# A change to a kernel

A Trainium2 kernel in raw Bass. Each change is traced through the code before it is run; then its result is given, and at the end why.

## The inputs

The reference program's inputs, by name, type and shape:

~~~text
L0_attn_x: float32 [4, 1024, 256]
L0_attn_Wq_down: float32 [256, 1024]
L0_attn_Wk_down: float32 [256, 1024]
L0_attn_Wv_down: float32 [256, 1024]
L0_attn_Wq_up_c: float32 [64, 8]
L0_attn_Wq_up_e: float32 [64, 8]
L0_attn_Wk_up_c: float32 [64, 8]
L0_attn_Wk_up_e: float32 [64, 8]
L0_attn_Wv_up: float32 [64, 16]
L0_attn_Wc: float32 [256, 256]
L0_ffn_router_w: float32 [8, 256]
L0_ffn_router_b: float32 [8]
L0_ffn_temperature: float32 [1]
L0_ffn_wg: float32 [8, 256, 512]
L0_ffn_wp: float32 [8, 256, 512]
L0_ffn_wo: float32 [8, 512, 256]
~~~

## The kernel

This version passes the check below. Parts that the changes do not touch are left out, as marked.

~~~python
import numpy as np
import concourse.bass as bass
from concourse import mybir
from contextlib import ExitStack
from collections import defaultdict
B, T, C, H, L, DH = 4, 1024, 256, 16, 64, 16
# ... lines 7 to 18 stand in the diff
BANKS = (([(7, 0, 512, 0)], 28, 1), ([(7, 512, 1024, 0)], 29, 1), ([(6, 0, 512, 0)], 15, 1),
         ([(4, 512, 640, 0), (6, 512, 896, 128)], 11, 4), ([(5, 0, 512, 0)], 23, 1),
         ([(1, 0, 256, 0), (5, 512, 768, 256)], 18, 4), ([(4, 0, 512, 0)], 8, 1), ([(3, 0, 512, 0)], 24, 1),
         ([(0, 0, 128, 0), (2, 0, 384, 128)], 3, 4))
MAXES = [(p, *bank) for p in range(2) for bank in BANKS]
# ... lines 24 to 30 stand in the diff
        self.bank, self.before, self.left, self.held, self.turn = {}, {}, [None] * 3, [False] * 3, 0
        self.score = {}
    def mark(self, sem, *key):
        self.count[sem] += 1
        self.at[key] = self.count[sem]
    def add(self, *item):
        self.order.append(item)
# ... lines 38 to 51 left out
class Model:
    def __init__(self):
        self.now = dict(P=0, A=0, D=0, G=0)
        self.end, self.s, self.x, self.open = {}, [], [], False
    def run(self, engine, ready, took, *key):
        self.now[engine] = max(self.now[engine], ready) + took
        done = self.now[engine] + LATE
        if key:
            self.end[key] = done
        return done
    def of(self, *key):
        return self.end.get(key, NEVER)
# ... lines 64 to 74 left out
def plan():
    p = Plan()
    add, mark, job, emptied, sjob = p.add, p.mark, p.job, p.emptied, p.sjob
# ... lines 78 to 89 left out
    def spaced(begin, end, n):
        return [begin + (end - begin) * i / n for i in range(n)]
    def router_weights():
        yield lambda: 0, -30000
        add("rw", 0)
        job("rw0")
        emptied("D", "rw0")
        job("rw1")
        emptied("A", "rw1")
        e = t.run("P", 0, 700)
        t.x.append(t.run("D", e, 200, "rw0"))
        t.x.append(t.run("A", e, 590, "rw1"))
        yield lambda: t.of("rw1"), -20000
        add("rw", 1)
        job("rw2")
        emptied("D", "rw2")
        t.x.append(t.run("D", t.run("P", 0, 500), 600))
    def projections():
        for u in range(NU):
            when = spaced(U * (u - 3) + PROJECT, U * (u - 3) + PROJECT + 800, 4) if u > 2 else spaced(-40000 + 15000 * u, -39000 + 15000 * u, 4)
# ... lines 110 to 151 left out
    def values():
        for b in range(B):
            when = spaced(U * (4 * b - 2), U * 4 * b - 1500, 8) if b else spaced(-25000, -24000, 8)
# ... lines 155 to 164 left out
    def maxima():
        for u in range(NU):
            when = spaced(U * (u - 1) - 1500, U * u - 1700, 20) if u else spaced(-10000, -9000, 20)
# ... lines 168 to 213 left out
    def batch_ends():
        for b in range(B - 1):
            when = spaced(U * (4 * b + 4) + 1500, U * (4 * b + 4) + (U * 2 if b < 2 else 3100), 22)
# ... lines 217 to 235 left out
            d = t.run("A", t.run("D", 0, 200), 400)
            yield lambda: d, when[13]
# ... lines 238 to 244 stand in the diff
            add("el", b)
            t.run("D", d, 600, "batch", b)
    def route(hf):
        for r in range(3):
            for part in "abcdefghi":
                add("r", hf, r, part)
                if part in "abgi":
                    mark("act_fn", "fn", hf, r, part)
                if part in "ab":
                    mark("dve_fn", "fv", hf, r, part)
                if part in "dfh":
                    job("r", hf, r, part)
                if part in "egi":
                    emptied("D", "r", hf, r, chr(ord(part) - 1))
                yield 1
        for part in "jklmnopq":
            add("r", hf, 3, part)
            if part == "j":
                mark("act_fn", "fn", hf, 3, part)
                mark("dve_fn", "fv", hf, 3, part)
            if part == "n":
                job("r", hf, 3, part)
# ... lines 267 to 288 stand in the diff
            b = u // 4
            if u >= 14:
# ... lines 291 to 314 left out
    def full(u, n):
# ... lines 316 to 324 left out
    def run(gen):
        for _ in gen:
            pass
# ... lines 328 to 334 stand in the diff
        heads = [(head[0](), head[1], i) for i, (_, head) in enumerate(streams) if head]
        heads = [h for h in heads if h[0] < NEVER]
        if not heads:
            break
        first = min(h[1] for h in heads if h[1] > -50000) if any(h[1] > -50000 for h in heads) else 0
        soon = [(when, i) for ready, when, i in heads if ready <= t.now["P"] + 40 and when <= first + AHEAD]
        i = min(soon)[1] if soon else min(h for h in heads if h[1] <= first + AHEAD)[2]
        streams[i][1] = next(streams[i][0], None)
# ... lines 343 to 349 stand in the diff
            add("cg", n)
            yield 1
        for size in groups:
# ... lines 353 to 358 left out
            for i in range(size):
                add("co", i0 + i, i)
                mark("act_co" if i % 2 else "dve_co", "co", i0 + i)
                if i % 4 == 3:
                    yield 1
# ... lines 364 to 381 stand in the diff
        add("tx", j)
# ... lines 383 to 415 left out
class Queue:
    def __init__(self, e):
        self.e, self.past = e, {}
    def wait_ge(self, sem, value):
# ... lines 420 to 432 stand in the diff
    with ctx:
        def sb(name, shape, dt=f32, c=ctx):
            return c.enter_context(nc.sbuf_tensor(name, shape, dt))
        def sem(name):
            return ctx.enter_context(nc.semaphore(name))
        pe_x, pe_s, pe_pv, pe_up = (sem(n) for n in ("pe_x", "pe_s", "pe_pv", "pe_up"))
        act_x, act_s, act_o, act_part, act_fn, act_ln, act_w, act_relu, act_ca, act_co, act_xh = (
            sem("act_" + n) for n in ("x", "s", "o", "part", "fn", "ln", "w", "relu", "ca", "co", "xh"))
        dve_x, dve_mm, dve_init, dve_we, dve_c, dve_ve, dve_nm, dve_lg, dve_fn, dve_z2, dve_mask, dve_pos, dve_wgt, dve_eid, dve_co, dve_yg, dve_wl, dve_h = (
            sem("dve_" + n) for n in ("x", "mm", "init", "we", "c", "ve", "nm", "lg", "fn", "z2", "mask", "pos",
                                      "wgt", "eid", "co", "yg", "wl", "h"))
# ... lines 444 to 451 stand in the diff
        X = ctx.enter_context(nc.psum_tensor("X", [128, 3, 512], f32))
        CST = sb("CST", [128, 3, 128])
        ident, upper, ones = (CST[:, i, :] for i in range(3))
        x1 = sb("x1", [128, 32, 256])
        wgt = sb("wgt", [128, 2, 32])
        posi = sb("posi", [128, 2, 32], i32)
# ... lines 458 to 473 stand in the diff
        lnr = [sb(f"lnr{i}", [128, 24]) for i in range(4)]
        yn1 = sb("yn1", [128, 2048])
        WC = sb("WC", [128, 2, C + E])
# ... lines 477 to 484 left out
        zt = sb("zt", [128, C])
# ... lines 486 to 506 left out
        P = sb("P", [128, 2, 3, 2, 512], c=att)
# ... lines 508 to 512 left out
        WH, WL = sb("WH", [128, 3, 2 * FF]), sb("WL", [128, 3, 2 * FF])
        xg, xh, xl = sb("xg", [128, 3, C]), sb("xh", [128, 2, 2, 128]), sb("xl", [128, 2, 2, 128])
        hh, hT = sb("hh", [128, 2, FF]), sb("hT", [128, 2, 4, 128])
        yt = ot[:, :].rearrange("p (a c) -> p a c", a=2)
        yg = yn1[:, :].rearrange("p (a s c) -> p a s c", a=4, s=2)
# ... lines 518 to 534 left out
            return *STEPS[n], 512 - width(n), width(n)
# ... lines 536 to 542 stand in the diff
            Q = [r[:, 0:ni] for r in rs]
# ... lines 544 to 549 stand in the diff
            return (2 * j + n) % 3
        block = ctx.enter_context(nc.Block())
        @block.sync
        def _(e):
            q = Queue(e)
            xTv = xT.rearrange("(k p) t -> p k t", p=128)
            e.dma_start(CST[:, :, :], cst[:, 0:3, :]).then_inc(d_cst, 16)
            e.dma_start(BMF[:, :, :], cst[:, 3:7, :]).then_inc(d_cst, 16)
            q.wait_ge(dve_init, 1)
            for i, w in enumerate((wup_q, wup_k, wup_v)):
                for a in range(2):
                    e.dma_start(UP[64 * a:64 * a + 64, i, 16 * a:16 * a + 16], w).then_inc(d_w[i], 16)
                e.dma_start(WD[i][:, :, :], wdT[i].rearrange("(j p) c -> p j c", p=128)).then_inc(d_w[i], 16)
            e.dma_start(XT[0][:, :, :], xTv[:, :, 0:T]).then_inc(d_xt[0], 16)
            e.dma_start(RP[:, :, :], rope).then_inc(d_c, 16)
            e.dma_start(WC[:, :, 0:C], wc.rearrange("(k p) n -> p k n", p=128)).then_inc(d_c, 16)
            e.dma_start(RW[:, :, :], rwT.rearrange("(k p) n -> p k n", p=128)).then_inc(d_c, 16)
            e.dma_start(RBT[:, 0:E], rb.partition_broadcast(128)).then_inc(d_c, 16)
            e.dma_start(RBT[:, E:E + 1], temp.partition_broadcast(128)).then_inc(d_c, 16)
# ... lines 569 to 578 left out
            for kind, *a in order:
                if kind == "pj" and a[2] == 1:
# ... lines 581 to 586 left out
                    for row in range(16, 128, 32):
                        e.dma_start(tr[row:row + 8, ch, :], tq[row + 8:row + 16, ch, :]).then_inc(d_sw[ch], 16)
                        e.dma_start(tr[row + 8:row + 16, ch, :], tq[row:row + 8, ch, :]).then_inc(d_sw[ch], 16)
# ... lines 590 to 612 left out
                elif kind == "pj" and a[1:] == [1, 2] and a[0] % 4 == 3:
                    b = a[0] // 4
                    e.dma_start(x1[:, 8 * b:8 * b + 8, :], x[b * T:(b + 1) * T, :].rearrange("(i p) c -> p i c", p=128)).then_inc(d_x, 16)
                elif kind == "pj" and a[1:] == [1, 2] and a[0] % 4 == 1 and a[0] // 4 < B - 1:
                    b = a[0] // 4 + 1
                    if b >= 2:
                        q.wait_ge(pe_s, scored("pj", 4 * (b - 2) + 3, 1))
# ... lines 620 to 628 stand in the diff
                    q.wait_ge(pe_s, scored("pj", 15, 1))
# ... lines 630 to 639 left out
                elif kind == "moe":
                    q.wait_ge(pe_pv, 192)
                    q.wait_ge(pe_x, at["x", "ot", 15, 1])
                    for i in range(22, 24):
                        src, w = ((wg, FF), (wp, FF), (wo, C))[i % 3]
                        e.dma_start(W[:, i * 1024:i * 1024 + 1024].rearrange("p (k f) -> p k f", f=w),
# ... lines 646 to 661 stand in the diff
                        q.wait_ge(act_co, at["co", n])
# ... lines 663 to 667 left out
        def _(e):
            q = Queue(e)
            q.wait_ge(d_cst, 32)
            for kind, *a in order:
# ... lines 672 to 729 left out
                elif kind == "m":
# ... lines 731 to 734 left out
                    for h in range(2):
                        b = claim(q, "m", u, n, h)
                        rows, both = slice(64 * h, 64 * h + 48), slice(64 * h, 64 * h + 64)
# ... lines 738 to 750 left out
                elif kind == "s":
# ... lines 752 to 758 left out
                    for h in range(2):
                        rows = slice(64 * h, 64 * h + 50)
# ... lines 761 to 804 left out
                elif kind == "r":
                    hf, r, step = a
                    nb, ni, i0, l, l4, R, Q, Z, Z2 = route_views(hf)
# ... lines 808 to 819 left out
                    elif step == "n":
# ... lines 821 to 825 left out
                        e.matmul(b[:, w:2 * w], ones, m, start=True, stop=True).then_inc(pe_x, 1)
# ... lines 827 to 833 left out
                elif kind == "up":
# ... lines 835 to 839 left out
                    for n in range(2):
# ... lines 841 to 845 left out
                        parts = [(kt, l, r) for kt in range(2) for l, r in ((xh, WH), (xh, WL), (xl, WH))]
# ... lines 847 to 850 left out
                elif kind == "th":
# ... lines 852 to 855 left out
                        t = e.transpose(b[:, kt * 128:kt * 128 + 128], hh[:, j % 2, kt * 128:kt * 128 + 128], ident)
# ... lines 857 to 868 stand in the diff
                    t.then_inc(pe_x, 1)
        @block.scalar
        def _(e):
            q = Queue(e)
            e.preload_act_table_set("natural_log_exp_and_others")
            for kind, *a in order:
# ... lines 875 to 881 left out
                elif kind == "pj":
                    u, ch, phase = a
                    cs = slice(ch * 512, ch * 512 + 512)
                    if phase == 1:
                        q.wait_ge(pe_s, scored("pj", u, ch))
                        if u:
                            q.wait_ge(pool_rope, at["B", u - 1, ch])
                        e.copy(tq[:, ch, :], half("pj", u, ch)[:, 0, :]).then_inc(act_s, 1)
                    elif phase == 3:
                        q.wait_ge(pool_rope, at["C", u, ch])
# ... lines 892 to 940 left out
                elif kind == "r":
                    hf, r, step = a
                    nb, ni, i0, l, l4, R, Q, Z, Z2 = route_views(hf)
                    if step in "abj":
                        q.wait_ge(dve_fn, at["fv", hf, r, step])
                    elif step in "gi":
                        q.wait_ge(dve_x, at["f", "r", hf, r, chr(ord(step) - 1)])
# ... lines 948 to 956 left out
                elif kind == "tx":
# ... lines 958 to 960 left out
                        q.wait_ge(pe_up, 2 * (j - 1))
# ... lines 962 to 973 stand in the diff
                elif kind == "up":
# ... lines 975 to 979 left out
                elif kind == "dn":
# ... lines 981 to 991 stand in the diff
                    e.activation(yg[:, n % 4, 0, :], yg[:, n % 4, 0, :], ACT.Identity, scale=wgt[:, 0, n:n + 1]).then_inc(act_ca, 1)
# ... lines 993 to 999 left out
        def _(e):
            q = Queue(e)
            chained = 0
            def link(t):
                nonlocal chained
                chained += 1
                t.then_inc(dve_c, 1)
            def linked():
                q.wait_ge(dve_c, chained)
            def red(out, in_, op):
                linked()
                link(e.tensor_reduce(out, in_, AX, op))
            def tt(out, in0, in1, op):
                linked()
                link(e.tensor_tensor(out, in0, in1, op))
            def ts(out, in0, s1, op0):
                linked()
                link(e.tensor_scalar(out, in0, s1, None, op0))
# ... lines 1018 to 1025 left out
            for kind, *a in order:
# ... lines 1027 to 1110 left out
                elif kind == "rs0":
# ... lines 1112 to 1115 left out
                    if k > 1:
                        q.wait_ge(dve_nm, k - 1)
                        if k <= 5:
                            q.wait_ge(pool_nrm, 8 * (k - 1))
# ... lines 1120 to 1124 left out
                elif kind == "rs1":
# ... lines 1126 to 1135 left out
                    e.scalar_tensor_tensor(out=nm, in0=mv[:, 0:n, 0], scalar=-1.0, in1=r, op0=ALU.mult, op1=ALU.mult).then_inc(dve_nm, 1)
                elif kind == "el":
# ... lines 1138 to 1142 left out
                    link(e.scalar_tensor_tensor(out=d, in0=d, scalar=RBT[:, E + 1:E + 2], in1=RBT[:, 0:E].unsqueeze(1).to_broadcast([128, 8, E]),
                                                op0=ALU.mult, op1=ALU.add))
                elif kind == "r":
# ... lines 1146 to 1154 stand in the diff
                        tt(hot, gates, bcast_e(best, ni), ALU.is_equal)
                        tt(R[4], hot, rev, ALU.mult)
                        red(Q[3], R[4], ALU.max)
                        tt(hot, R[4], bcast_e(Q[3], ni), ALU.is_equal)
                    if step in "aj" and r:
                        q.wait_ge(act_fn, at["fn", hf, r - 1, "i"])
                        if step == "j":
                            linked()
                            e.tensor_tensor(l4, l4, over_i(Z2v[1]), ALU.subtract).then_inc(dve_fn, 1)
                        else:
                            tt(l4, l4, over_i(Z2v[1]), ALU.subtract)
                    if step == "a":
                        red(Q[0], l, ALU.max)
                        linked()
                        e.tensor_tensor(l, l, bcast_e(Q[0], ni), ALU.subtract).then_inc(dve_fn, 1)
# ... lines 1170 to 1172 left out
                    elif step == "c":
# ... lines 1174 to 1176 left out
                        e.tensor_reduce(Z2v[0], l.rearrange("p (b i) e -> p b e i", b=nb), AX, ALU.max).then_inc(dve_z2, 1)
                    elif step == "e":
                        q.wait_ge(pe_x, at["x", "r", hf, r, "d"])
                        e.tensor_reduce(cmx[0:nb * E, :], bank("r", hf, r, "d")[0:nb * E, 0:128], AX, ALU.max).then_inc(dve_x, 1)
                        q.wait_ge(dve_x, at["f", "r", hf, r, "d"])
                        e.tensor_scalar(dgm[0:nb * E, 0:nb * E], CST[0:nb * E, 0, 0:nb * E], cmx[0:nb * E, :], None, ALU.mult).then_inc(dve_mask, 1)
                    elif step == "g":
                        q.wait_ge(pe_x, at["x", "r", hf, r, "f"])
                        e.tensor_tensor(l4, l4, over_i(bank("r", hf, r, "f")[:, 0:nb * E].rearrange("p (b e) -> p b e", b=nb)),
                                        ALU.subtract).then_inc(dve_x, 1)
# ... lines 1187 to 1190 left out
                    elif step == "k":
# ... lines 1192 to 1197 left out
                        q.wait_ge(pool_init, 3)
# ... lines 1199 to 1203 left out
                    elif step == "m":
# ... lines 1205 to 1210 left out
                        e.tensor_tensor(wgt[:, 1, i0:i0 + ni], Q[5], Q[1], ALU.mult).then_inc(dve_wgt, 1)
                        e.tensor_tensor(R[3], R[1], R[2], ALU.add).then_inc(dve_mask, 1)
                    elif step == "o":
# ... lines 1214 to 1217 left out
                        link(e.tensor_tensor_scan(F4, ones[:, 0:1].to_broadcast([128, w]), tot, 0.0, ALU.mult, ALU.add))
                        tt(F5, F4, tot, ALU.subtract)
# ... lines 1220 to 1238 stand in the diff
                        f5 = R[5].rearrange("p a b -> p (a b)").rearrange("p (e i) -> p i e", e=E)
                        for s_ in range(2):
                            tt(R[6], R[1 + s_], f5, ALU.mult)
# ... lines 1242 to 1252 stand in the diff
                    j, = a
                    v = bank("tx", j)[:, 0:256].rearrange("p (k t) -> p k t", k=2)
                    q.wait_ge(act_xh, j + 1)
# ... lines 1256 to 1267 stand in the diff
                elif kind == "up":
                    j, = a
                    q.wait_ge(pe_up, 2 * j + 2)
                    q.wait_ge(act_relu, j + 1)
                    e.tensor_tensor(hh[:, j % 2, :], hh[:, j % 2, :], S[j % 2][:, 1, :], ALU.mult).then_inc(dve_h, 1)
                elif kind == "th":
                    j, = a
                    q.wait_ge(pe_x, at["x", "th", j])
                    if j >= 2:
# ... lines 1277 to 1283 stand in the diff
                    q.wait_ge(act_ca, n + 1)
                    linked()
                    link(e.scalar_tensor_tensor(out=z, in0=z, scalar=2.0, in1=yg[:, s, 0, :], op0=ALU.mult, op1=ALU.add))
# ... lines 1287 to 1293 left out
                elif kind == "co":
                    n, i = a
                    if i % 2 == 0:
                        q.wait_ge(dve_nm, 5 + (n >= 24))
                        e.tensor_scalar(x1[:, n, :], x1[:, n, :], lnr[1][:, i:i + 1], lnr[3][:, i:i + 1], ALU.mult, ALU.add).then_inc(dve_co, 1)
        @block.gpsimd
        def _(e):
# ... lines 1301 to 1308 stand in the diff
                    cs = slice(ch * 512, ch * 512 + 512)
                    if phase == 2:
# ... lines 1311 to 1314 left out
                        e.tensor_tensor(t1[:, ch, :], tq[:, ch, :], RP[:, 0, cs], ALU.mult).then_inc(pool_rope, 1)
                        q.wait_ge(d_sw[ch], 128 * (u + 1))
                        e.tensor_tensor(tr[:, ch, :], tr[:, ch, :], RP[:, 1, cs], ALU.mult).then_inc(pool_rope, 1)
                        q.wait_ge(pool_rope, at["B", u, ch])
                        e.tensor_tensor(t1[:, ch, :], t1[:, ch, :], tr[:, ch, :], ALU.add).then_inc(pool_rope, 1)
                    elif phase == 3:
                        q.wait_ge(act_part, at["h", u, ch])
                        e.tensor_tensor(pl[:, cs].bitcast(f32r), t1[:, ch, :], ph[:, cs], ALU.subtract).then_inc(pool_rope, 1)
                elif kind == "s":
                    u, n, pr = a
                    if n in EDGE:
                        g = 12 * u + n
                        q.wait_ge(act_s, scored("s", u, n, pr))
                        e.affine_select(P[:, pr, g % 3, :, 0:128], P[:, pr, g % 3, :, 0:128], pattern=[[0, 2], [1, 128]],
                                        compare_op=ALU.is_ge, fill=zero, base=0, channel_multiplier=-1).then_inc(pool_tri, 1)
                elif kind == "en":
                    b, i = a
                    q.wait_ge(dve_nm, b + 1)
                    z = x1[:, b * 8 + i, :]
# ... lines 1334 to 1371 stand in the diff
    import concourse.bacc as bacc
    from concourse.bass_utils import run_bass_kernel_spmd
# ... lines 1374 to 1379 left out
    cst = np.stack([np.eye(128), np.where(p[:, None] < p[None, :], 1.0, 0.0), np.ones((128, 128)), *sel, *later], 1).astype(np.float32)
# ... lines 1381 to 1383 left out
    rope = np.zeros((16, 2, T), np.float32)
# ... lines 1385 to 1389 left out
    rope = c(np.tile(np.repeat(rope[perm], 2, 0), (4, 1, 1)))
    x = a["L0_attn_x"].reshape(N, C)
    wdT = np.stack([a[f"L0_attn_W{n}_down"].T for n in "qkv"])
    arrays = {
# ... lines 1394 to 1397 left out
        "rwT": c(a["L0_ffn_router_w"].T), "rb": c(a["L0_ffn_router_b"]), "temp": c(a["L0_ffn_temperature"]),
        "wg": c(a["L0_ffn_wg"]), "wp": c(a["L0_ffn_wp"]), "wo": c(a["L0_ffn_wo"]),
    }
# ... lines 1401 to 1408 stand in the diff
    return r.results[0]["out"].reshape(_OUT[0])
~~~

## The check

Each version is built for the chip and then run in the instruction-level simulator with its race detector on. The run must end, and the outputs must be finite and agree with the reference within bounds. A version can fail by a data race, a semaphore race, a deadlock, NaN or inf, wrong values, a read of memory that it has not written, or a refusal by the build. The simulator fills memory that was never written with NaN and refuses most reads of bytes that still belong to an earlier tile.

## Change 1, to the kernel above

~~~diff
--- before.py
+++ after.py
@@ -7,12 +7,11 @@
 N = B * T
 E, FF = 8, 512
 NU = 16
-GB = ((0, 1, 2), (3,))
-GI = tuple(len(g) * T // 128 for g in GB)
-HT = tuple(2 * n + E - 1 for n in GI)
-HM = max(HT)
-TILES = [(hf, i) for hf in range(2) for i in range(HT[hf])]
-NT = len(TILES)
+NB = T // 128
+REG = N + 128
+ZERO = E * REG
+TA, TB, NT = 2 * (B - 1) * NB - E + 1, 2 * (B - 1) * NB + E - 1, 2 * B * NB + E - 1
+TC = NT - TA
 WSZ = 2 * FF * 2 + 4 * C
 STEPS = [(q, kb) for q in range(2) for kb in range(4 * q + 4)]
 ROWS = (0, 2, 4, 6, 1, 5, 3, 7)
@@ -24,7 +23,8 @@
 EDGE = [n for n, (q, kb) in enumerate(STEPS) if kb >= 4 * q]
 NEVER, LATE, U, AHEAD, PAIR = 1 << 60, 200, 4608, 3000, 0.55
 SWAP, PROJECT = 4000, 100
-ROUTED = 3 * 9 + 8 + GI[0] + 1
+ROUTED = 3 * 9 + 8
+FILLS = 128
 class Plan:
     def __init__(self):
         self.order, self.at, self.count = [], {}, defaultdict(int)
@@ -238,7 +238,7 @@
             add("rs1", "e", b, 8)
             d = t.run("D", d, 1600)
             for i in range(8):
-                yield lambda: d, when[14 + i]
+                yield lambda: d if free() else NEVER, when[14 + i]
                 add("en", b, i)
                 t.run("G", d, 560)
             yield lambda: d, when[21]
@@ -267,22 +267,30 @@
             if part == "o":
                 emptied("D", "r", hf, 3, "n")
             yield 1
-        for i in range(8 * GB[hf][0], 8 * GB[hf][0] + GI[hf]):
+        for part in {B - 2: "s", B - 1: "tu"}.get(hf, ""):
+            add("r", hf, 3, part)
+            if part == "u":
+                add("rows")
+            yield 1
+        for i in range(NB * hf, NB * hf + NB):
             add("sc", hf, i)
             yield 1
-    def clear_rows():
-        rows = [(hf, h) for hf in range(2) for h in range(HT[hf])]
-        for (hf, h), when in zip(rows, spaced(U, U * 11, len(rows))):
+    def rows():
+        for i, when in enumerate(spaced(U, U * 12, FILLS)):
             yield lambda: 0 if stage[0] else NEVER, when
-            add("z", hf, h)
-        t.end["z",] = 0
-    def first_route():
-        when = spaced(U * 13.07, U * 14.785, 60)
-        parts, done = route(0), 0
-        for i in range(ROUTED):
-            yield lambda: max(done, t.of("z"), t.of("batch", 2)), when[min(i, 59)]
+            add("z", i)
+    def free():
+        return 8 <= stage[0] % 24 < 15 or stage[0] == 24 * NU - 1
+    def routes():
+        for b in range(B - 1):
+            start = U * (4 * b + 4) + (U * 2 + 1500 if b < 2 else 4900)
+            parts, done = route(b), 0
+            when = spaced(start, start + (U * 2 if b < 2 else U * 1.6), ROUTED + (b == B - 2)) + spaced(start + U * 1.6, start + U * 2.4, NB)
+            for i in range(ROUTED + (b == B - 2) + NB):
+                yield lambda: max(done, t.of("batch", b)) if i < len(when) - NB or free() else NEVER, when[i]
+                next(parts)
+                done = t.now["P"] + (1500 if i < 27 else 2500 if i < len(when) - NB else 1800)
             next(parts, None)
-            done = t.now["P"] + (1500 if i < 27 else 2500)
     def scores():
         for u in range(NU):
             yield lambda: max(t.of("kq", u), t.of("m", u)), U * u
@@ -328,7 +336,7 @@
     ropes, parts, stage = [], defaultdict(int), [0]
     fold()
     streams = [[g, None] for g in (scores(), products(), outputs(), rotary(), stores(), projections(), maxima(), values(), batch_ends(),
-                                   router_weights(), clear_rows(), first_route())]
+                                   router_weights(), rows(), routes())]
     for stream in streams:
         stream[1] = next(stream[0])
     while True:
@@ -343,7 +351,7 @@
     assert all(head is None for i, (_, head) in enumerate(streams) if i != 3)
     add("moe")
     def combine(hf, groups):
-        i0 = 8 * GB[hf][0]
+        i0 = (0, 24)[hf]
         n1 = i0 + sum(groups)
         add("cw", hf)
         for n in range(i0, min(i0 + 3, n1)):
@@ -364,18 +372,16 @@
             i0 += size
     def rest():
         yield from batch_end(B - 1)
-        yield from route(1)
+        yield from route(B - 1)
     early, late = rest(), combine(0, (24,))
     done = [0, 0]
     def other(j):
-        if j < HT[0] + 2:
-            if done[0] < 1.272 * j:
+        if j < TA:
+            while done[0] < 2.05 * j:
                 done[0] += 1
                 next(early, None)
-            if j == HT[0] - 7:
-                run(early)
-        elif j >= HT[0] + 3:
-            if done[1] < 1.051 * (j - HT[0] - 2.5):
+        elif j >= TB + 2:
+            while done[1] < 1.8 * (j - TB - 1.5):
                 done[1] += 1
                 next(late, None)
     def turn_x(j):
@@ -420,13 +426,12 @@
         if self.past.get(sem.name, 0) < value:
             self.past[sem.name] = value
             self.e.wait_ge(sem, value)
-def program(nc, x, xT, wdT, wup_q, wup_k, wup_v, wc, cst, rope, rwT, rb, temp, wg, wp, wo, xs0, xs1, ys0, ys1, out):
+def program(nc, x, xT, wdT, wup_q, wup_k, wup_v, wc, cst, rope, rwT, rb, temp, wg, wp, wo, xs, ys, out):
     f32, f32r, bf, i32 = mybir.dt.float32, mybir.dt.float32r, mybir.dt.bfloat16, mybir.dt.int32
     ALU = mybir.AluOpType
     ACT = mybir.ActivationFunctionType
     AX = mybir.AxisListType.X
     NEG = -3.0e38
-    xs, ys = (xs0, xs1), (ys0, ys1)
     pl_ = plan()
     order, at = pl_.order, pl_.at
     ctx = ExitStack()
@@ -444,8 +449,8 @@
         pool_rope, pool_init, pool_nrm, pool_wl, pool_tri = (sem("pool_" + n) for n in ("rope", "init", "nrm", "wl", "tri"))
         d_cst, d_c, d_x, d_z, d_fw, d_o = (sem("d_" + n) for n in ("cst", "c", "x", "z", "fw", "o"))
         d_w, d_kq, d_m, d_g, d_one = ([sem(f"d_{n}{i}") for i in range(3)] for n in ("w", "kq", "m", "g", "one"))
-        d_xt, d_sc, d_sw = ([sem(f"d_{n}{i}") for i in range(2)] for n in ("xt", "sc", "sw"))
-        d_y = [[sem(f"d_y{hf}{i}") for i in range(2)] for hf in range(2)]
+        d_xt, d_sw, d_y = ([sem(f"d_{n}{i}") for i in range(2)] for n in ("xt", "sw", "y"))
+        d_sc = [sem(f"d_sc{i}") for i in range(B)]
         d_cb = [sem(f"d_cb{i}") for i in range(4)]
         S = [ctx.enter_context(nc.psum_tensor(f"S{i}", [128, 2, 512], f32)) for i in range(2)]
         O = ctx.enter_context(nc.psum_tensor("O", [128, 512], f32))
@@ -458,16 +463,18 @@
         lg = sb("lg", [128, 32, E])
         RBT = sb("RBT", [128, E + 2])
         RW = sb("RW", [128, 2, E])
-        eidx = sb("eidx", [1, 2, HM], i32)
-        rt = [sb(f"rt{i}", [128, 24, E]) for i in range(8)]
-        rs = [sb(f"rs{i}", [128, 24]) for i in range(8)]
-        re_ = [sb(f"re{i}", [128, 3 * E]) for i in range(8)]
+        eidx, erow, zrow = sb("eidx", [1, NT], i32), sb("erow", [1, NT], i32), sb("zrow", [1, E], i32)
+        start, used, filled, begun = (sb(n, [128, E]) for n in ("start", "used", "filled", "begun"))
+        rt = [sb(f"rt{i}", [128, NB, E]) for i in range(8)]
+        rs = [sb(f"rs{i}", [128, NB]) for i in range(8)]
+        re_ = [sb(f"re{i}", [128, E]) for i in range(8)]
         rei = sb("rei", [128, E], i32)
-        IOT = sb("IOT", [128, HM])
-        cmpj = sb("cmpj", [1, HM, E])
-        cmps = sb("cmps", [1, HM])
-        cmx = sb("cmx", [24, 1])
-        dgm = sb("dgm", [24, 24])
+        IOT = sb("IOT", [128, TA])
+        cmpj, cmpk = sb("cmpj", [1, TA, 2 * E]), sb("cmpk", [1, TA, 2 * E])
+        left, base, upto2, jump2 = (sb(n, [128, 2 * E]) for n in ("left", "base", "upto2", "jump2"))
+        cmps = sb("cmps", [1, TA])
+        cmx = sb("cmx", [E, 1])
+        dgm = sb("dgm", [E, E])
         REV = sb("REV", [128, E])
         st6 = sb("st6", [128, 2, 6])
         mv = sb("mv", [128, 24, 2])
@@ -536,7 +543,7 @@
         def bcast_e(v, n):
             return v.unsqueeze(2).to_broadcast([128, n, E])
         def route_views(hf):
-            nb, ni, i0 = len(GB[hf]), GI[hf], 8 * GB[hf][0]
+            nb, ni, i0 = 1, NB, NB * hf
             l = lg[:, i0:i0 + ni, :]
             l4 = l.rearrange("p (b i) e -> p b i e", b=nb)
             R = [r[:, 0:ni, :] for r in rt]
@@ -544,6 +551,10 @@
             Z = [r[:, 0:E] for r in re_]
             Z2 = [r[:, 0:nb * E] for r in re_]
             return nb, ni, i0, l, l4, R, Q, Z, Z2
+        def table(j):
+            return 1 if j < TA else 2
+        def expert(e, j):
+            return e.value_load(eidx[0:1, j:j + 1], min_val=0, max_val=E - 1)
         def fetched(j):
             return d_g[j % 3], 16 * (j // 3 + 1)
         def wslot(j, n):
@@ -620,9 +631,16 @@
                         q.wait_ge(pe_s, scored("v", b - 2, 3))
                     e.dma_start(XT[b % 2][:, :, :], xTv[:, :, b * T:(b + 1) * T]).then_inc(d_xt[b % 2], 16)
                 elif kind == "z":
-                    hf, h = a
+                    i, = a
+                    r = (ZERO + 128) // FILLS
+                    e.dma_start(ys[i * r:i * r + r, :], x[0:r, :]).then_inc(d_z, 16)
+                elif kind == "rows":
                     q.wait_ge(pool_init, 1)
-                    e.dma_start(xs[hf][h * 128:h * 128 + 128, :], zt[:, :]).then_inc(d_z, 16)
+                    q.wait_ge(dve_eid, 2)
+                    e.dma_start(xs[ZERO:ZERO + 128, :], zt[:, :]).then_inc(d_z, 16)
+                    for i in range(E):
+                        row = e.value_load(zrow[0:1, i:i + 1], min_val=0, max_val=ZERO - 128)
+                        e.dma_start(xs[bass.ds(row, 128), :], zt[:, :]).then_inc(d_z, 16)
                 elif kind == "fw":
                     u, = a
                     q.wait_ge(pe_s, scored("s", u - 1, 11, 1))
@@ -646,16 +664,25 @@
                                     src[i // 3].rearrange("(k p) f -> p k f", p=128)).then_inc(d_fw, 16)
                 elif kind == "fe":
                     j, = a
-                    hf, i = TILES[j]
-                    q.wait_ge(d_sc[hf], 32 * GI[hf])
+                    if j < TA:
+                        for b in range(B - 1):
+                            q.wait_ge(d_sc[b], 32 * NB)
+                    else:
+                        q.wait_ge(d_sc[B - 1], 32 * NB)
+                        q.wait_ge(d_z, 16 * (FILLS + E + 1))
                     if j >= 3:
                         q.wait_ge(pe_x, at["x", "tx", j - 3])
-                    e.dma_start(xg[:, j % 3, :], xs[hf][i * 128:i * 128 + 128, :]).then_inc(d_g[j % 3], 16)
+                    q.wait_ge(dve_eid, table(j))
+                    row = e.value_load(erow[0:1, j:j + 1], min_val=0, max_val=ZERO)
+                    e.dma_start(xg[:, j % 3, :], xs[bass.ds(row, 128), :]).then_inc(d_g[j % 3], 16)
                 elif kind == "dn":
                     j, = a
-                    hf, i = TILES[j]
+                    row = e.value_load(erow[0:1, j:j + 1], min_val=0, max_val=ZERO)
+                    q.wait_ge(d_z, 16 * FILLS)
+                    if j > TA:
+                        q.wait_ge(d_y[(j - 1) % 2], 16 * ((j + 1) // 2))
                     q.wait_ge(act_x, at["f", "dn", j])
-                    e.dma_start(ys[hf][i * 128:i * 128 + 128, :], yt[:, j % 2, :]).then_inc(d_y[hf][j % 2], 16)
+                    e.dma_start(ys[bass.ds(row, 128), :], yt[:, j % 2, :]).then_inc(d_y[j % 2], 16)
                 elif kind == "co":
                     n, i = a
                     if i % 2:
@@ -857,12 +884,11 @@
                     t.then_inc(pe_x, 1)
                 elif kind == "dn":
                     j, = a
-                    hf, i = TILES[j]
                     b = claim(q, "dn", j)
                     q.wait_ge(dve_x, at["f", "th", j])
-                    q.wait_ge(dve_eid, hf + 1)
+                    q.wait_ge(dve_eid, table(j))
                     q.wait_ge(d_fw, 24 * 16)
-                    ex = e.value_load(eidx[0:1, hf, i:i + 1], min_val=0, max_val=E - 1)
+                    ex = expert(e, j)
                     for kt in range(4):
                         t = e.matmul(b[:, 0:256], hT[:, j % 2, kt, :], W[:, bass.ds(ex * WSZ + 4 * FF + kt * C, C)],
                                      start=kt == 0, stop=kt == 3)
@@ -962,12 +988,11 @@
                     e.copy(xh[:, j % 2, :, :].bitcast(f32r), bank("tx", j)[:, 0:256].rearrange("p (k t) -> p k t", k=2)).then_inc(act_xh, 1)
                 elif kind == "sp":
                     j, n = a
-                    hf, i = TILES[j]
                     w = wslot(j, n)
                     if n == 0:
-                        q.wait_ge(dve_eid, hf + 1)
+                        q.wait_ge(dve_eid, table(j))
                         q.wait_ge(d_fw, 24 * 16)
-                        ex = e.value_load(eidx[0:1, hf, i:i + 1], min_val=0, max_val=E - 1)
+                        ex = expert(e, j)
                     if 2 * j + n >= 3:
                         q.wait_ge(pe_up, 2 * j + n - 2)
                     e.copy(WH[:, w, :].bitcast(f32r), W[:, bass.ds(ex * WSZ + n * 2 * FF, 2 * FF)]).then_inc(act_w, 1)
@@ -981,11 +1006,10 @@
                     j, = a
                     q.wait_ge(pe_x, at["x", "dn", j])
                     if j >= 2:
-                        hf = TILES[j - 2][0]
-                        q.wait_ge(d_y[hf][j % 2], 16 * (sum(t[0] == hf and k % 2 == j % 2 for k, t in enumerate(TILES[:j - 1]))))
+                        q.wait_ge(d_y[j % 2], 16 * (j // 2))
                     e.copy(yt[:, j % 2, :], bank("dn", j)[:, 0:256]).then_inc(act_x, 1)
                 elif kind == "cw":
-                    q.wait_ge(dve_wgt, a[0] + 1)
+                    q.wait_ge(dve_wgt, B - 1 + a[0])
                 elif kind == "ca":
                     hf, n, i = a
                     q.wait_ge(d_cb[n % 4], 32 * (n // 4 + 1))
@@ -1146,9 +1170,27 @@
                     hf, r, step = a
                     nb, ni, i0, l, l4, R, Q, Z, Z2 = route_views(hf)
                     Z2v = [z.rearrange("p (b e) -> p b e", b=nb) for z in Z2]
-                    ht, w = HT[hf], ni * E
+                    w = ni * E
                     def over_i(z):
                         return z.unsqueeze(2).to_broadcast([128, nb, 8, E])
+                    def whole(out, count, more):
+                        ts(rei[:, :], count, more, ALU.add)
+                        ts(rei[:, :], rei[:, :], 7, ALU.arith_shift_right)
+                        linked()
+                        link(e.tensor_copy(out, rei[:, :]))
+                    def tiles(j0, n, m, upto, jump, first=None):
+                        c, d = cmpj[:, 0:n, 0:m], cmpk[:, 0:n, 0:m]
+                        linked()
+                        link(e.tensor_tensor(c, upto[0:1, :].unsqueeze(1).to_broadcast([1, n, m]),
+                                             IOT[0:1, 0:n].unsqueeze(2).to_broadcast([1, n, m]), ALU.is_le))
+                        tt(d, c, jump[0:1, :].unsqueeze(1).to_broadcast([1, n, m]), ALU.mult)
+                        red(cmps[:, 0:n], d, ALU.add)
+                        linked()
+                        link(e.scalar_tensor_tensor(out=cmps[:, 0:n], in0=IOT[0:1, 0:n], scalar=128.0, in1=cmps[:, 0:n], op0=ALU.mult, op1=ALU.add))
+                        if first is not None:
+                            ts(cmps[:, 0:n], cmps[:, 0:n], first[0:1, 0:1], ALU.add)
+                        ts(erow[:, j0:j0 + n], cmps[:, 0:n], float(ZERO), ALU.min)
+                        red(cmps[:, 0:n], c, ALU.add)
                     def first_best(gates, best, hot):
                         rev = REV[:, :].unsqueeze(1).to_broadcast([128, ni, E])
                         red(best, gates, ALU.max)
@@ -1220,19 +1262,16 @@
                         tt(F5, F5, b[:, 0:w], ALU.add)
                         e.tensor_reduce(Z[2], tot.rearrange("p (e i) -> p e i", e=E), AX, ALU.add).then_inc(dve_x, 1)
                         q.wait_ge(dve_x, at["f", "r", hf, 3, "n"])
-                        ts(rei[:, :], Z[2], 127.0, ALU.add)
-                        ts(rei[:, :], rei[:, :], 7, ALU.arith_shift_right)
-                        linked()
-                        link(e.tensor_copy(Z[3], rei[:, :]))
+                        if hf == 0:
+                            q.wait_ge(pool_init, 4)
+                            link(e.tensor_copy(used[:, :], start[:, :]))
                     elif step == "p":
                         F5 = R[5].rearrange("p a b -> p (a b)")
                         linked()
-                        link(e.tensor_tensor_scan(Z[4], ones[:, 0:E], Z[3], 0.0, ALU.mult, ALU.add))
                         link(e.tensor_tensor_scan(Z[5], ones[:, 0:E], Z[2], 0.0, ALU.mult, ALU.add))
-                        tt(Z[6], Z[4], Z[3], ALU.subtract)
                         tt(Z[7], Z[5], Z[2], ALU.subtract)
-                        linked()
-                        link(e.scalar_tensor_tensor(out=Z[6], in0=Z[6], scalar=128.0, in1=Z[7], op0=ALU.mult, op1=ALU.subtract))
+                        tt(Z[6], used[:, :], Z[7], ALU.subtract)
+                        tt(used[:, :], used[:, :], Z[2], ALU.add)
                         f5 = F5.rearrange("p (e i) -> p e i", e=E)
                         tt(f5, f5, Z[6].unsqueeze(2).to_broadcast([128, E, ni]), ALU.add)
                     elif step == "q":
@@ -1242,11 +1281,51 @@
                             red(Q[6], R[6], ALU.add)
                             linked()
                             e.tensor_copy(posi[:, s_, i0:i0 + ni], Q[6]).then_inc(dve_pos, 1)
-                        link(e.tensor_tensor(cmpj[:, 0:ht, :], re_[4][0:1, 0:E].unsqueeze(1).to_broadcast([1, ht, E]),
-                                             IOT[0:1, 0:ht].unsqueeze(2).to_broadcast([1, ht, E]), ALU.is_le))
-                        red(cmps[:, 0:ht], cmpj[:, 0:ht, :], ALU.add)
-                        linked()
-                        e.tensor_scalar(eidx[:, hf, 0:ht], cmps[:, 0:ht], float(E - 1), None, ALU.min).then_inc(dve_eid, 1)
+                    elif step == "s":
+                        count, full, upto, first, jump = Z[0], Z[3], Z[4], Z[5], Z[6]
+                        tt(count, used[:, :], start[:, :], ALU.subtract)
+                        whole(begun[:, :], count, 127.0)
+                        whole(full, count, 0.0)
+                        linked()
+                        link(e.tensor_tensor_scan(upto, ones[:, 0:E], full, 0.0, ALU.mult, ALU.add))
+                        linked()
+                        link(e.tensor_scalar(jump, full, -128.0, float(REG), ALU.mult, ALU.add))
+                        tiles(0, TA, E, upto, jump)
+                        tt(first, upto, full, ALU.subtract)
+                        linked()
+                        link(e.tensor_scalar(first, first, -1.0, float(TA), ALU.mult, ALU.add))
+                        ts(first, first, 0.0, ALU.max)
+                        tt(filled[:, :], first, full, ALU.min)
+                        linked()
+                        e.tensor_copy(eidx[:, 0:TA], cmps[:, 0:TA]).then_inc(dve_eid, 1)
+                    elif step == "t":
+                        count, ends = Z[0], Z[3]
+                        linked()
+                        link(e.tensor_copy(zrow[:, :], used[0:1, :]))
+                        tt(count, used[:, :], start[:, :], ALU.subtract)
+                        whole(ends, count, 127.0)
+                        linked()
+                        link(e.tensor_tensor(left[:, 0:E], begun[:, :], filled[:, :], ALU.subtract))
+                        link(e.tensor_tensor(left[:, E:2 * E], ends, begun[:, :], ALU.subtract))
+                        linked()
+                        link(e.scalar_tensor_tensor(out=base[:, 0:E], in0=filled[:, :], scalar=128.0, in1=start[:, :], op0=ALU.mult, op1=ALU.add))
+                        link(e.scalar_tensor_tensor(out=base[:, E:2 * E], in0=begun[:, :], scalar=128.0, in1=start[:, :], op0=ALU.mult,
+                                                    op1=ALU.add))
+                    elif step == "u":
+                        linked()
+                        link(e.tensor_tensor_scan(upto2[:, :], ones[:, 0:2 * E], left[:, :], 0.0, ALU.mult, ALU.add))
+                        tt(left[:, :], upto2[:, :], left[:, :], ALU.subtract)
+                        linked()
+                        link(e.scalar_tensor_tensor(out=base[:, :], in0=left[:, :], scalar=-128.0, in1=base[:, :], op0=ALU.mult, op1=ALU.add))
+                        linked()
+                        link(e.memset(jump2[:, 2 * E - 1:2 * E], float(2 * ZERO)))
+                        link(e.tensor_tensor(jump2[:, 0:2 * E - 1], base[:, 1:2 * E], base[:, 0:2 * E - 1], ALU.subtract))
+                        tiles(TA, TC, 2 * E, upto2[:, :], jump2[:, :], base)
+                        linked()
+                        link(e.tensor_scalar(cmpk[:, 0:TC, 0], cmps[:, 0:TC], float(E), -float(E), ALU.is_ge, ALU.mult))
+                        tt(cmps[:, 0:TC], cmps[:, 0:TC], cmpk[:, 0:TC, 0], ALU.add)
+                        linked()
+                        e.tensor_scalar(eidx[:, TA:NT], cmps[:, 0:TC], float(E - 1), None, ALU.min).then_inc(dve_eid, 1)
                 elif kind == "moe":
                     q.wait_ge(pe_pv, 192)
                 elif kind == "tx":
@@ -1256,12 +1335,11 @@
                     e.tensor_tensor(xl[:, j % 2, :, :].bitcast(f32r), v, xh[:, j % 2, :, :], ALU.subtract).then_inc(dve_x, 1)
                 elif kind == "sp":
                     j, n = a
-                    hf, i = TILES[j]
                     w = wslot(j, n)
                     if n:
-                        q.wait_ge(dve_eid, hf + 1)
+                        q.wait_ge(dve_eid, table(j))
                         q.wait_ge(d_fw, 24 * 16)
-                        ex = e.value_load(eidx[0:1, hf, i:i + 1], min_val=0, max_val=E - 1)
+                        ex = expert(e, j)
                         q.wait_ge(act_w, 2 * j + 2)
                         e.tensor_tensor(WL[:, w, :].bitcast(f32r), W[:, bass.ds(ex * WSZ + 2 * FF, 2 * FF)], WH[:, w, :],
                                         ALU.subtract).then_inc(dve_wl, 1)
@@ -1277,7 +1355,8 @@
                         q.wait_ge(pe_x, at["x", "dn", j - 2])
                     e.tensor_copy(hT[:, j % 2, :, :], bank("th", j).rearrange("p (k t) -> p k t", k=4)).then_inc(dve_x, 1)
                 elif kind == "cw":
-                    q.wait_ge(d_sc[a[0]], 32 * GI[a[0]])
+                    for b in (range(B - 1), (B - 1,))[a[0]]:
+                        q.wait_ge(d_sc[b], 32 * NB)
                 elif kind == "ca":
                     hf, n, i = a
                     z, s = x1[:, n, :], n % 4
@@ -1301,8 +1380,9 @@
             q = Queue(e)
             zero = e.to_reg(0.0)
             e.memset(zt[:, :], 0.0).then_inc(pool_init, 1)
-            e.iota(IOT[:, :], pattern=[[1, HM]], base=0, channel_multiplier=0, allow_small_or_imprecise_dtypes=True).then_inc(pool_init, 1)
+            e.iota(IOT[:, :], pattern=[[1, TA]], base=0, channel_multiplier=0, allow_small_or_imprecise_dtypes=True).then_inc(pool_init, 1)
             e.iota(REV[:, :], pattern=[[-1, E]], base=E, channel_multiplier=0, allow_small_or_imprecise_dtypes=True).then_inc(pool_init, 1)
+            e.iota(start[:, :], pattern=[[REG, E]], base=0, channel_multiplier=0, allow_small_or_imprecise_dtypes=True).then_inc(pool_init, 1)
             for kind, *a in order:
                 if kind == "pj":
                     u, ch, phase = a
@@ -1334,38 +1414,36 @@
                     e.tensor_scalar(z, z, lnr[1][:, i:i + 1], lnr[3][:, i:i + 1], ALU.mult, ALU.add).then_inc(pool_nrm, 1)
                 elif kind == "sc":
                     hf, i = a
-                    q.wait_ge(pool_nrm, 8 * (GB[hf][-1] + 1))
-                    q.wait_ge(d_z, 16 * NT)
+                    q.wait_ge(pool_nrm, NB * (hf + 1))
                     q.wait_ge(dve_pos, 2 * hf + 2)
                     for s_ in range(2):
-                        e.indirect_dma_start(out=xs[hf], out_offset=bass.IndirectOffsetOnAxis(ap=posi[:, s_, i:i + 1], axis=0),
+                        e.indirect_dma_start(out=xs, out_offset=bass.IndirectOffsetOnAxis(ap=posi[:, s_, i:i + 1], axis=0),
                                              in_=x1[:, i, :], in_offset=None).then_inc(d_sc[hf], 16)
                 elif kind == "moe":
                     q.wait_ge(pe_pv, 192)
                 elif kind == "sp":
                     j, n = a
-                    hf, i = TILES[j]
                     w = wslot(j, n)
                     if n == 0:
-                        q.wait_ge(dve_eid, hf + 1)
+                        q.wait_ge(dve_eid, table(j))
                         q.wait_ge(d_fw, 24 * 16)
-                        ex = e.value_load(eidx[0:1, hf, i:i + 1], min_val=0, max_val=E - 1)
+                        ex = expert(e, j)
                         q.wait_ge(act_w, 2 * j + 1)
                         e.tensor_tensor(WL[:, w, :].bitcast(f32r), W[:, bass.ds(ex * WSZ, 2 * FF)], WH[:, w, :],
                                         ALU.subtract).then_inc(pool_wl, 1)
                 elif kind == "cw":
                     hf, = a
+                    last = (TB, NT)[hf]
                     for s_ in range(2):
-                        q.wait_ge(d_y[hf][s_], 16 * sum(t[0] == hf and k % 2 == s_ for k, t in enumerate(TILES)))
-                    q.wait_ge(dve_pos, 2 * hf + 2)
+                        q.wait_ge(d_y[s_], 16 * ((last + 1 - s_) // 2))
+                    q.wait_ge(dve_pos, 2 * (B - 1 + hf))
                     q.wait_ge(pe_x, at["x", "et", 3, 3])
                 elif kind == "cg":
                     n, = a
                     if n >= 4:
                         q.wait_ge(dve_yg, n - 3)
-                    hf = int(n >= 24)
                     for s_ in range(2):
-                        e.indirect_dma_start(out=yg[:, n % 4, s_, :], out_offset=None, in_=ys[hf],
+                        e.indirect_dma_start(out=yg[:, n % 4, s_, :], out_offset=None, in_=ys,
                                              in_offset=bass.IndirectOffsetOnAxis(ap=posi[:, s_, n:n + 1], axis=0)).then_inc(d_cb[n % 4], 16)
 _OUT = ((B, T, C), "float32")
 def kernel(**inputs):
@@ -1401,8 +1479,8 @@
     nc = bacc.Bacc("TRN2", target_bir_lowering=False, num_devices=1)
     f32 = mybir.dt.float32
     aps = {k: nc.dram_tensor(k, v.shape, f32, kind="ExternalInput").ap() for k, v in arrays.items()}
-    for n in ("xs0", "xs1", "ys0", "ys1"):
-        aps[n] = nc.dram_tensor(n, (HT[int(n[2])] * 128, C), f32, kind="Internal").ap()
+    for n in ("xs", "ys"):
+        aps[n] = nc.dram_tensor(n, (ZERO + 128, C), f32, kind="Internal").ap()
     aps["out"] = nc.dram_tensor("out", (N, C), f32, kind="ExternalOutput").ap()
     program(nc, **aps)
     r = run_bass_kernel_spmd(nc, [arrays], core_ids=[0])
~~~

### Trace

1. Hunks in order.
- Constants: GB/GI/HT/TILES go; NB=8, REG=4224, ZERO=33792, TA=41, TB=55, NT=71, TC=30, ROUTED=35, FILLS=128.
- Planner: `en` and scatters gated by `free()`; `routes()` runs batches 0..2; parts s/t/u and item `rows`; `rows()` emits 128 `z`; `combine` and `other` repaced.
- Tensors: one `xs`, one `ys`; `d_sc` four, `d_y` two; `erow`, `zrow`, `start`, `used`, `filled`, `begun`, `cmpk`, `left`, `base`, `upto2`, `jump2`; rt/rs/re_ shrink.
- Sync: `z` fills `ys`; `rows` zeroes parts of `xs`; `fe` and `dn` use `erow`.
- PE/ACT/DVE/Pool: `table(j)`, `expert`, new d_y, dve_wgt and dve_pos counts.
- DVE: steps o, p, q, s, t, u. Pool: `start` iota, scatter and gather on `xs`/`ys`.

2. Are the tile counts large enough? Three batches give 24*128*2 = 6144 rows over 8 experts. Sum of floors is at least (6144-8*127)/128 = 40.06, hence 41 = TA. Sum of ceilings is at most 7160/128 = 55.9, hence 55 = TB. For 8192 rows: 9208/128 = 71.9, hence 71 = NT. All three constants are exact bounds.

3. Region size. The two picks of a token are distinct experts (`first_best`), so at most 4096 rows per expert. The largest `used[7]` is 29568+4096 = 33664 = ZERO-128, the `max_val` of `zrow`. A 128-row zero write ends at ZERO at the latest, inside the region of its expert.

4. Positions, steps o and p. `used` is copied from `start` at hf 0 after `pool_init` 4, the fourth Pool increment, which is the iota. The copy has no preceding `linked()`, but it reads only `start`; step p opens with `linked()`. Z[5] is the inclusive scan of counts, Z[7] the exclusive one, Z[6] = used - Z[7]. F5 is the rank in expert-major order, so F5+Z[6] = used[e] + rank within e. `used` grows by Z[2] after Z[6] has read it, through `tt`, which waits. Batch 1 continues where batch 0 stopped.

5. Table one, step s. With full = (6,0,5,...): upto = (6,6,11,...), jump = 4224-128*full. Tile 0: no upto <= 0, row 0, expert 0. Tile 6: two entries hold, row = 768 + (4224-768) + 4224 = 8448 = start[2], expert 2. An expert without a full tile is skipped correctly. Tile 40 lies below the sum of full, so its count is at most 7. `erow` is written before `red(cmps, c)`, whose `linked()` waits for it; the increment of `dve_eid` comes later still, so readers at value 1 see both.

6. Table two. `filled` = min(max(41-first,0), full); left = (begun-filled, ends-begun), 16 entries. `base` less 128 times the exclusive prefix gives start+128*(filled+offset), with `begun` for `filled` in the second half, after adding 128*j. jump2[k] = base[k+1]-base[k], telescoping from base[0] as `first`. Past the end, 2*ZERO is added; base[15] is at least 29568-3840, so `min` yields ZERO. Expert count 16 becomes 8, then 7; counts 8..15 become 0..7. IOT is 41 wide and TC is 30. Are the unlinked neighbours in t and u hazards? The pairs write disjoint slices and read values settled by the earlier `linked()`. They close.

7. Is every row fetched written? Tiles 0..40 are full, and `fe` waits `d_sc[0..2]` at 256 = 16 scatters*16. Tiles from 41 wait `d_sc[3]` and d_z at 16*137; 128 fills + 1 + 8 = 137. The tail of a last partial tile lies within [used, used+128), zeroed. The dummy tile is zeroed at ZERO. `zrow` is written in t, several `linked()` waits before `dve_eid` reaches 2, which `rows` waits for.

8. d_z has two meanings: `dn` waits 16*128 while `rows` increments the same semaphore. Can `rows` increments fill it? `dn` 0 should appear early, since `early` advances 2.05 per j and `u` sits near entry 59, j about 28. That wait stands before the `rows` DMAs on the same sync queue, so they are not yet issued. Closed.

9. `ys` fills: 33920/128 = 265 rows each, 128*265 = 33920, whole tensor, complete before the first `dn` write. Tiles of A and B have distinct rows, apart from repeated dummy ZERO writes. For j > 41, `d_y[(j-1)%2]` at 16*((j+1)//2): j=42 waits d_y[1] at 336, odd tiles 1..41 being 21. This waits for tile 41 before 42 is written, so dummies are serialized. The Trainium skill's DMA page says only completion semaphores order DMAs; this is such a wait.

10. d_y counts. ACT at j=2 waits 16 (tile 0), at j=70 waits 16*35 (tiles 0..68). One DMA per parity is in flight, so no mixing. `cw` 0 waits 16*28 and 16*27: even tiles 0..54 are 28, odd are 27. `cw` 1: 36 and 35 for 71 tiles. dve_wgt 3 and 4, dve_pos 6 and 8 match one and two increments per batch.

11. Concurrent use of one DRAM tensor. Batch 3 scatters into `xs` while tiles 0..40 are read: its rows start at the `used` of phase A, beyond every full tile. Zero writes lie beyond the final `used`. The hf 0 gathers read rows in tiles up to 54 while 55 and on are written elsewhere. By real bytes none overlap. Would a detector count whole tensors? The earlier code already had many unordered scatters into one `xs[hf]`; that suggests actual rows but leaves some risk.

12. Planner. `routes` lengths: 43 for b 0 and 1; 44 for b 2, equal to 27+8+1+8. `free()` becomes true at stage 383, so the stream can drain. `rest` lost its forced `run(early)`: route(3) has 27+8+2+8 = 45 yields, plus a batch end of roughly 22, about 67; the cap at j=40 is 82. It finishes near j 33, before `fe` 41 is likely issued. `cw` 0 now starts at j=57 instead of 58; the lag of `dn` behind j is in left-out lines, so its order is not shown.

13. Space: rt, rs and re_ give back 4096+512+512 bytes, more than `cmpj`/`cmpk` (+3488) and the small tables take. The new DVE operands are SBUF fp32 or int32 on partition 0 or all 128; counts stay far below 2^24. Pool touches no PSUM.

14. Weighing: no printed line gives a certain fault. The riskiest new access is the hf 0 gather from `ys` beside later `dn` writes; it is closed by `q.wait_ge(d_y[s_], 16 * ((last + 1 - s_) // 2))` with TB=55 as the exact bound. Residual risks are the detector's view of `xs`/`ys` and the unseen `dn` lag. The forecast is a pass.

Verdict before the run: it passes the check (chance of passing: 72 in 100).

### Result

The version passed the check. It also gave the right result on a Trainium2 chip.

## Why change 1 passed

A near version produced NaN or inf:

~~~text
NonfiniteError: ys has 4864 nan elements, 14.84375% of the runs that the gather moves
~~~

From that version to this one (the hunks that bear on the fault; 9 others are left out):

~~~diff
--- before.py
+++ after.py
@@ -11,6 +11,6 @@
 REG = N + 128
 ZERO = E * REG
-TA, TB, TC = 2 * (B - 1) * NB - E + 1, E, 2 * NB + E - 1 - 1
-NT = TA + TB + TC
+TA, TB, NT = 2 * (B - 1) * NB - E + 1, 2 * (B - 1) * NB + E - 1, 2 * B * NB + E - 1
+TC = NT - TA
 WSZ = 2 * FF * 2 + 4 * C
 STEPS = [(q, kb) for q in range(2) for kb in range(4 * q + 4)]
@@ -460,5 +465,5 @@
         RW = sb("RW", [128, 2, E])
         eidx, erow, zrow = sb("eidx", [1, NT], i32), sb("erow", [1, NT], i32), sb("zrow", [1, E], i32)
-        start, used, filled = (sb(n, [128, E]) for n in ("start", "used", "filled"))
+        start, used, filled, begun = (sb(n, [128, E]) for n in ("start", "used", "filled", "begun"))
         rt = [sb(f"rt{i}", [128, NB, E]) for i in range(8)]
         rs = [sb(f"rs{i}", [128, NB]) for i in range(8)]
@@ -625,4 +631,8 @@
                         q.wait_ge(pe_s, scored("v", b - 2, 3))
                     e.dma_start(XT[b % 2][:, :, :], xTv[:, :, b * T:(b + 1) * T]).then_inc(d_xt[b % 2], 16)
+                elif kind == "z":
+                    i, = a
+                    r = (ZERO + 128) // FILLS
+                    e.dma_start(ys[i * r:i * r + r, :], x[0:r, :]).then_inc(d_z, 16)
                 elif kind == "rows":
                     q.wait_ge(pool_init, 1)
@@ -1268,13 +1285,11 @@
                         count, full, upto, first, jump = Z[0], Z[3], Z[4], Z[5], Z[6]
                         tt(count, used[:, :], start[:, :], ALU.subtract)
-                        ts(rei[:, :], count, 0.0, ALU.add)
-                        ts(rei[:, :], rei[:, :], 7, ALU.arith_shift_right)
-                        linked()
-                        link(e.tensor_copy(full, rei[:, :]))
+                        whole(begun[:, :], count, 127.0)
+                        whole(full, count, 0.0)
                         linked()
                         link(e.tensor_tensor_scan(upto, ones[:, 0:E], full, 0.0, ALU.mult, ALU.add))
                         linked()
                         link(e.tensor_scalar(jump, full, -128.0, float(REG), ALU.mult, ALU.add))
-                        tiles(0, TA, upto, jump, None)
+                        tiles(0, TA, E, upto, jump)
                         tt(first, upto, full, ALU.subtract)
                         linked()
@@ -1285,34 +1300,31 @@
                         e.tensor_copy(eidx[:, 0:TA], cmps[:, 0:TA]).then_inc(dve_eid, 1)
                     elif step == "t":
-                        count, left, upto, first, jump, at_ = Z[0], Z[3], Z[4], Z[5], Z[6], Z[7]
+                        count, ends = Z[0], Z[3]
                         linked()
                         link(e.tensor_copy(zrow[:, :], used[0:1, :]))
-                        linked()
-                        link(e.scalar_tensor_tensor(out=at_, in0=filled[:, :], scalar=128.0, in1=start[:, :], op0=ALU.mult, op1=ALU.add))
-                        linked()
-                        link(e.tensor_copy(erow[:, TA:TA + TB], at_[0:1, :]))
-                        link(e.tensor_copy(eidx[:, TA:TA + TB], IOT[0:1, 0:E]))
                         tt(count, used[:, :], start[:, :], ALU.subtract)
-                        ts(rei[:, :], count, 127.0, ALU.add)
-                        ts(rei[:, :], rei[:, :], 7, ALU.arith_shift_right)
-                        linked()
-                        link(e.tensor_copy(left, rei[:, :]))
-                        tt(left, left, filled[:, :], ALU.subtract)
-                        linked()
-                        link(e.tensor_scalar(left, left, -1.0, 0.0, ALU.add, ALU.max))
+                        whole(ends, count, 127.0)
+                        linked()
+                        link(e.tensor_tensor(left[:, 0:E], begun[:, :], filled[:, :], ALU.subtract))
+                        link(e.tensor_tensor(left[:, E:2 * E], ends, begun[:, :], ALU.subtract))
+                        linked()
+                        link(e.scalar_tensor_tensor(out=base[:, 0:E], in0=filled[:, :], scalar=128.0, in1=start[:, :], op0=ALU.mult, op1=ALU.add))
+                        link(e.scalar_tensor_tensor(out=base[:, E:2 * E], in0=begun[:, :], scalar=128.0, in1=start[:, :], op0=ALU.mult,
+                                                    op1=ALU.add))
                     elif step == "u":
-                        left, upto, first, jump, at_ = Z[3], Z[4], Z[5], Z[6], Z[7]
-                        linked()
-                        link(e.tensor_tensor_scan(upto, ones[:, 0:E], left, 0.0, ALU.mult, ALU.add))
-                        tt(first, upto, left, ALU.subtract)
-                        linked()
-                        link(e.scalar_tensor_tensor(out=at_, in0=first, scalar=-128.0, in1=at_, op0=ALU.mult, op1=ALU.add))
-                        ts(at_, at_, 128.0, ALU.add)
-                        linked()
-                        link(e.memset(jump[:, E - 1:E], float(2 * ZERO)))
-                        link(e.tensor_tensor(jump[:, 0:E - 1], at_[:, 1:E], at_[:, 0:E - 1], ALU.subtract))
-                        tiles(TA + TB, TC, upto, jump, at_)
-                        linked()
-                        e.tensor_copy(eidx[:, TA + TB:NT], cmps[:, 0:TC]).then_inc(dve_eid, 1)
+                        linked()
+                        link(e.tensor_tensor_scan(upto2[:, :], ones[:, 0:2 * E], left[:, :], 0.0, ALU.mult, ALU.add))
+                        tt(left[:, :], upto2[:, :], left[:, :], ALU.subtract)
+                        linked()
+                        link(e.scalar_tensor_tensor(out=base[:, :], in0=left[:, :], scalar=-128.0, in1=base[:, :], op0=ALU.mult, op1=ALU.add))
+                        linked()
+                        link(e.memset(jump2[:, 2 * E - 1:2 * E], float(2 * ZERO)))
+                        link(e.tensor_tensor(jump2[:, 0:2 * E - 1], base[:, 1:2 * E], base[:, 0:2 * E - 1], ALU.subtract))
+                        tiles(TA, TC, 2 * E, upto2[:, :], jump2[:, :], base)
+                        linked()
+                        link(e.tensor_scalar(cmpk[:, 0:TC, 0], cmps[:, 0:TC], float(E), -float(E), ALU.is_ge, ALU.mult))
+                        tt(cmps[:, 0:TC], cmps[:, 0:TC], cmpk[:, 0:TC, 0], ALU.add)
+                        linked()
+                        e.tensor_scalar(eidx[:, TA:NT], cmps[:, 0:TC], float(E - 1), None, ALU.min).then_inc(dve_eid, 1)
                 elif kind == "moe":
                     q.wait_ge(pe_pv, 192)
@@ -1422,5 +1434,5 @@
                 elif kind == "cw":
                     hf, = a
-                    last = (TA + TB, NT)[hf]
+                    last = (TB, NT)[hf]
                     for s_ in range(2):
                         q.wait_ge(d_y[s_], 16 * ((last + 1 - s_) // 2))
~~~

The easiest place to break is the first combine: it gathers `ys` for batches 0 to 2 while later tiles are still unwritten. Every row of those batches must lie in the tiles counted by `last`.

In this version `left[:, 0:E]` is `begun` minus `filled`, so the scan puts all tiles begun by batch 2 ahead of those that only batch 3 opens. Tiles 0 to 40 are full ones. The begun tiles number at most (6144 + 8*127)/128, which rounds down to 55 = `TB`, and `last = (TB, NT)[hf]` makes Pool wait 28 and 27 completions. This bound comes from the code.

The near version placed one tile per expert after the first 41, so `last` was 49. The full tiles can number up to 48, so one expert may still hold several tiles when `filled` stops at 41; only one of them fell inside the 49. The message fits: 4864/0.1484375 = 32768 elements, one gather of 128 rows by 256, of which 19 rows were never written. The message names neither the gather nor the rows, but the rows likely belong to the last experts in the scan, since `filled` uses up the 41 tiles from the first expert on.

The `ys` fills alone would probably turn that NaN into wrong finite values (not run); the tile order and `TB` remove the cause.

The trace in hindsight. The forecast was right. Steps 2, 6, 10 and 11 decided it: the bound of 55, the sixteen entries of `left`, the counts 28 and 27, and hf 0 rows confined to tiles up to 54. The trace never says outright that the begun half comes first in the scan, which is what makes 55 the right count. Steps 8, 9 and 12 rest partly on the left-out placement of `dn` items: if `rows` came before the first `dn`, the shared `d_z` could have been filled early. The pass settles that for this order, and settles the doubt in step 11 about detection over the whole of `xs` and `ys`. The build also bears out the space estimate of step 13.

To carry over. When a gather may start after a prefix of data-dependent tiles, check that the tile order puts every row it needs inside that prefix for every possible split, and that the completion count uses the same bound. A filled buffer does not show this.
